# A change to a kernel

A Trainium2 kernel in raw Bass for eight cores. Each change is traced through the code before it is run; then its result is given, and at the end why.

## The inputs

From the reference program:

~~~python
kernel_name = 'mk_seq_preln_d1_jaxref_r8_b2f98b'
_drawn_inputs = setup_inputs
def setup_inputs(seed: int=0):
    np.random.seed(seed)
    _w = jnp.asarray
    def _L0_attn_setup():
        import jax, jax.numpy as jnp
        import numpy as np
        N_HEADS = 32
        ROPE_THETA = 10000.0
        def _rope_cos_sin(sl, head_dim, dtype):
            inv_freq = 1.0 / ROPE_THETA ** (jnp.arange(0, head_dim, 2, dtype=jnp.float32) / head_dim)
            pos = jnp.arange(sl, dtype=jnp.float32)
            freqs = pos[:, None] * inv_freq[None, :]
            emb = jnp.concatenate([freqs, freqs], axis=-1)
            return (jnp.cos(emb).astype(dtype), jnp.sin(emb).astype(dtype))
        def _rotate_half(x):
            h = x.shape[-1] // 2
            return jnp.concatenate([-x[..., h:], x[..., :h]], axis=-1)
        key = jax.random.key(seed)
        ks = jax.random.split(key, 5)
        bs, sl, hs = (2, 256, 512)
        scale = hs ** (-0.5)
        return {'hidden_states': jax.random.normal(ks[0], (bs, sl, hs), jnp.float32), 'wq': jax.random.normal(ks[1], (hs, hs), jnp.float32) * scale, 'wk': jax.random.normal(ks[2], (hs, hs), jnp.float32) * scale, 'wv': jax.random.normal(ks[3], (hs, hs), jnp.float32) * scale, 'wo': jax.random.normal(ks[4], (hs, hs), jnp.float32) * scale}
    _L0_attn_in = _L0_attn_setup()
    def _L0_ffn_setup():
        import jax, jax.numpy as jnp
        import numpy as np
        import math
        B, S, IN, OUT = (4, 256, 512, 512)
        E, R, K = (8, 64, 128)
        SCALE = 64.0 / 64.0
        MULTIPLIER = 1.0
        key = jax.random.key(seed)
        ks = jax.random.split(key, 6)
        return {'x': jax.random.normal(ks[0], (B, S, IN), jnp.float32), 'W_org': jax.random.normal(ks[1], (OUT, IN), jnp.float32) * 0.02, 'lora_down': jax.random.normal(ks[2], (E, IN, R), jnp.float32) * 0.02, 'lora_up': jax.random.normal(ks[3], (E, R, OUT), jnp.float32) * 0.02, 'lora_keys': jax.random.normal(ks[4], (E, K), jnp.float32), 'Wq': jax.random.normal(ks[5], (K, IN), jnp.float32) * 0.02}
    _L0_ffn_in = _L0_ffn_setup()
    _d = {'L0_attn_hidden_states': _L0_attn_in['hidden_states'], 'L0_attn_wq': _L0_attn_in['wq'], 'L0_attn_wk': _L0_attn_in['wk'], 'L0_attn_wv': _L0_attn_in['wv'], 'L0_attn_wo': _L0_attn_in['wo'], 'L0_ffn_W_org': _L0_ffn_in['W_org'], 'L0_ffn_lora_down': _L0_ffn_in['lora_down'], 'L0_ffn_lora_up': _L0_ffn_in['lora_up'], 'L0_ffn_lora_keys': _L0_ffn_in['lora_keys'], 'L0_ffn_Wq': _L0_ffn_in['Wq']}
    _x0 = _d['L0_attn_hidden_states']
    _d['L0_attn_hidden_states'] = jax.random.normal(jax.random.fold_in(jax.random.key(seed), 1), (2, 1024, 512), dtype=_x0.dtype)
    del _x0
    return _d
def setup_inputs(seed=0):
    import zlib
    import numpy as np
    out = dict(_drawn_inputs(seed))
    spreads = {}
    factors = {'L0_ffn_lora_keys': 23.6, 'L0_ffn_Wq': 27.221}
    for name, (base, spread) in spreads.items():
        noise = np.random.default_rng([zlib.crc32(name.encode()), seed]).standard_normal(out[name].shape)
        drawn = base * np.exp(spread * noise) if base else spread * noise
        out[name] = jnp.asarray(drawn.astype(out[name].dtype))
    for name, factor in factors.items():
        out[name] = (out[name] * factor).astype(out[name].dtype)
    return out
~~~

## The kernel

This version passes the check below. Parts that the changes do not touch are left out, as marked.

~~~python
from contextlib import ExitStack
import concourse.bass as bass
from concourse import mybir
ALU = mybir.AluOpType
ACT = mybir.ActivationFunctionType
AX = mybir.AxisListType
F32 = mybir.dt.float32
F32R = mybir.dt.float32r
BF16 = mybir.dt.bfloat16
P = 128
CORES = 8
HEADS = 32
THETA = 10000.0
EPS = 1e-5
EXPERTS, RANK, KEY = 8, 64, 128
EARLY_BLOCKS = {1: [(0, 0)], 2: [(0, 1)], 3: [(1, 0)], 4: [(1, 1)], 9: [(0, 2)], 10: [(1, 2)], 11: [(2, 0), (2, 1)]}
DMA = 16
def wait(eng, sem, value):
    if value > 0:
        eng.wait_ge(sem, value)
# ... lines 21 to 25 left out
        s.DC = dim // P
        s.CT = 512
        s.NC = seq // s.CT
        s.TT = s.CT // P
        s.KT = seq // P
        s.SG = HEADS // 16
        s.NU = 2 * s.SG
        s.GH = 4
        s.G = HEADS // s.GH
# ... lines 35 to 39 left out
MP = 2
RING = 3
def exact_product(pe, out, a_hi, a_lo, b_hi, b_lo, first, last, **how):
    pe.matmul(out, a_hi, b_hi, start=first, stop=False, **how)
    pe.matmul(out, a_hi, b_lo, start=False, stop=False, **how)
    return pe.matmul(out, a_lo, b_hi, start=False, stop=last, **how)
# ... lines 46 to 57 left out
class Stacks:
    def __init__(s, nc, z, sb, sem):
# ... lines 60 to 65 left out
        s.parts = {n: nc.dram_tensor(f"{n}_parts", [z.NC * z.G, 3, 2, z.HALF, z.GH, z.CT], BF16,
# ... lines 67 to 71 left out
    def load(s, sp, g, tc):
        z, par = s.z, g % RING
        own_q, own_k = (s.parts[n][g + tc * z.G].rearrange("s f e h t -> (s f e) (h t)") for n in "qk")
        row = 0
        for part, n in Q_RUNS:
# ... lines 77 to 79 left out
        row = 0
        for part, times in K_PARTS:
# ... lines 82 to 87 left out
class RowMax:
# ... lines 89 to 91 left out
        s.z, s.c, s.stacks = z, c, stacks
# ... lines 93 to 122 left out
        s.before = s.turn_at[0, z.NC - 1] + 1
# ... lines 124 to 132 left out
    def fill(s, pe, banks, lo, hi):
        z = s.z
        for k in range(lo, hi):
# ... lines 136 to 146 left out
            for j in range(heads):
                mm = pe.matmul(bank[:, j * width:(j + 1) * width], s.stacks.q[par][0:z.ROWS, qc, h0 + j, qt * P:(qt + 1) * P],
                               s.stacks.k[par][0:z.ROWS, kc, h0 + j, 0:width],
                               start=(j == 0), stop=(kc < qc), skip_group_check=True)
            if kc == qc:
                last_keys = bank[:, 0:heads * width].rearrange("p (h k) -> p h k", h=heads)[:, :, width - P:]
                after = s.c["causal"][:, :].rearrange("p (a k) -> p a k", a=1).broadcast_to([P, heads, P])
                mm = pe.matmul(last_keys, s.c["ident_b"][:, :], after, start=False, stop=True, skip_group_check=True)
            mm.then_inc(s.s_item, 1)
    def negate(s, dve, g, qc):
        base = MP * (s.z.NC * g + qc)
        m = s.top[:, g % 2, qc].rearrange("p h t -> p (h t)")
        part = [s.neg[:, qc, n].rearrange("p h t -> p (h t)") for n in range(MP)]
# ... lines 160 to 163 left out
    def take(s, dve, banks, lo, hi):
        z = s.z
        for k in range(lo, hi):
# ... lines 167 to 174 left out
            to = (s.top2[:, par] if kc < qc else s.top[:, par, qc])[:, h:h + heads, qt]
# ... lines 176 to 192 left out
class Values:
# ... lines 194 to 199 left out
    def copy(s, pool, g, chunk):
        z = s.z
        to = s.group[g % 2][:, chunk * z.TT:(chunk + 1) * z.TT, :, 0:z.HD]
        pool.tensor_copy(to.rearrange("p t h f -> p (t h) f"),
                         s.all[:, chunk, g].rearrange("p t (h f) -> p (t h) f", f=z.HD)).then_inc(s.s_group, 1)
    def residual(s):
        return s.all[:, :, :, :, :].rearrange("p c g t f -> p (c g t f)").rearrange("p (n d) -> p n d", n=s.z.KT)
class Finish:
    def __init__(s, nc, z, c, sb, sem):
        s.z, s.c = z, c
        s.LAST = z.G // 2 - 1
# ... lines 211 to 233 left out
        s.bounce = nc.dram_tensor("out_by_group", [z.G, z.GH, 2 * z.HD, z.S], F32, kind="Internal").ap()
        s.inverse = nc.dram_tensor("inverse_by_group", [z.G, z.GH, z.S], F32, kind="Internal").ap()
    def rows_out(s, sp, g):
        sp.wait_ge(s.s_raw, s.z.NC * (g + 1))
        sp.dma_start(s.bounce[g].rearrange("h r t -> (h r) t"),
                     s.raw[:, :, :].rearrange("p c t -> p (c t)")).then_inc(s.s_bounce, DMA)
    def sums_in(s, sp, g):
        z = s.z
        sp.wait_ge(s.s_bounce, DMA * (g + 1))
        wait(sp, s.s_back, DMA * g)
        sp.dma_start(s.sums[:, :], s.bounce[g][:, z.HD].rearrange("h (x y) -> h x y", x=P // z.GH)).then_inc(s.s_sums, DMA)
    def rows_in(s, sp, g):
        z, half = s.z, 64 * (g % 2)
        sp.wait_ge(s.s_bounce, DMA * (g + 1))
        wait(sp, s.s_div, g // 2)
        sp.dma_start(s.num[half:half + 64, :], s.bounce[g][:, 0:z.HD]).then_inc(s.s_num, DMA)
    def invert(s, dve, g):
        dve.wait_ge(s.s_sums, DMA * (g + 1))
        dve.reciprocal(s.sums[:, :], s.sums[:, :]).then_inc(s.s_inv, 1)
    def inverse_out(s, sp, g):
        sp.wait_ge(s.s_inv, g + 1)
        sp.dma_start(s.inverse[g].rearrange("h (x y) -> h x y", x=P // s.z.GH), s.sums[:, :]).then_inc(s.s_back, DMA)
    def inverse_in(s, sp, g):
        z, half = s.z, 64 * (g % 2)
        sp.wait_ge(s.s_back, DMA * (g + 1))
        one = s.inverse[g:g + 1].rearrange("a h t -> h a t").broadcast_to([z.GH, z.HD, z.S])
        sp.dma_start(s.inv[half:half + 64, :], one).then_inc(s.s_spread, DMA)
    def divide(s, eng, pair):
        eng.wait_ge(s.s_num, DMA * (2 * pair + 2))
        eng.wait_ge(s.s_spread, DMA * (2 * pair + 2))
        wait(eng, s.s_lo, pair)
        eng.tensor_tensor(s.attn[:, :], s.num[:, :], s.inv[:, :], ALU.mult).then_inc(s.s_div, 1)
    def upper(s, eng, copy, pair):
        eng.wait_ge(s.s_div, pair + 1)
        copy(s.hi[:, pair, :], s.attn[:, :]).then_inc(s.s_hi, 1)
    def lower(s, eng, pair):
        eng.wait_ge(s.s_hi, pair + 1)
        eng.tensor_tensor(s.lo[:, pair, :], s.attn[:, :], s.hi[:, pair, :].bitcast(F32), ALU.subtract).then_inc(s.s_lo, 1)
    def divide_first(s, dve):
        dve.wait_ge(s.s_num, DMA * (s.z.G - 1))
        dve.wait_ge(s.s_spread, DMA * (s.z.G - 1))
        dve.wait_ge(s.s_lo, s.LAST)
        dve.tensor_tensor(s.attn[0:64, :], s.num[0:64, :], s.inv[0:64, :], ALU.mult).then_inc(s.s_div, 1)
    def upper_first(s, dve):
        dve.wait_ge(s.s_div, s.LAST + 1)
        dve.tensor_copy(s.hi[0:64, s.LAST, :], s.attn[0:64, :]).then_inc(s.s_hi, 1)
    def lower_first(s, dve):
        dve.wait_ge(s.s_hi, s.LAST + 1)
        dve.tensor_tensor(s.lo[0:64, s.LAST, :], s.attn[0:64, :], s.hi[0:64, s.LAST, :].bitcast(F32),
                          ALU.subtract).then_inc(s.s_lo, 1)
    def turn_last(s, pe, chunk, bank):
        z = s.z
        pe.wait_ge(s.s_raw, z.NC * (z.G - 1) + chunk + 1)
        for t in range(z.TT):
            mm = pe.transpose(bank[:, t * P:(t + 1) * P], s.raw[:, chunk, t * P:(t + 1) * P], s.c["ident"][:, :])
        mm.then_inc(s.s_turned, 1)
    def divide_last(s, dve, chunk, bank):
# ... lines 291 to 295 left out
        wait(dve, s.s_rows, chunk)
        each = s.inv_last[:, :, :].rearrange("p t (h a) -> p (t h) a", a=1).broadcast_to([P, z.TT * z.GH, z.HD])
        dve.tensor_tensor(s.attn_last[:, :, :, :].rearrange("p t h f -> p (t h) f"),
                          rows[:, :, :, 0:z.HD].rearrange("p t h f -> p (t h) f"), each, ALU.mult).then_inc(s.s_last, 1)
    def turn_back(s, pe, chunk, bank):
        pe.wait_ge(s.s_last, chunk + 1)
        for t in range(s.z.TT):
            mm = pe.matmul(bank[64:, t * P:(t + 1) * P], s.attn_last[:, t].rearrange("p h f -> p (h f)"), s.c["ident"][:, :],
                           start=True, stop=True)
        mm.then_inc(s.s_rows, 1)
    def cols(s, chunk):
        return slice(chunk * s.z.CT, (chunk + 1) * s.z.CT)
    def upper_last(s, eng, copy, chunk, bank):
        eng.wait_ge(s.s_rows, chunk + 1)
        copy(s.hi[64:, s.LAST, s.cols(chunk)], bank[64:, :]).then_inc(s.s_hi, 1)
    def lower_last(s, dve, chunk, bank):
        cols = s.cols(chunk)
        dve.wait_ge(s.s_hi, s.LAST + chunk + 2)
        dve.tensor_tensor(s.lo[64:, s.LAST, cols], bank[64:, :], s.hi[64:, s.LAST, cols].bitcast(F32),
                          ALU.subtract).then_inc(s.s_lo, 1)
def project_tile(pe, z, c, finish, bank, n, blocks):
    cols = slice(n * P, (n + 1) * P)
    for k in blocks:
        pe.wait_ge(finish.s_lo, k + 1 + (n // z.TT + 1 if k == finish.LAST else 0))
        mm = exact_product(pe, bank, finish.hi[:, k, cols], finish.lo[:, k, cols], c["wo_hi"][:, k], c["wo_lo"][:, k],
                           k == 0, k == finish.LAST, skip_group_check=True)
    return mm
def layer_kernel(nc, z, x, w_in, rope, w_o, w_org, down_t, up, keys_t, wq, out):
    with ExitStack() as keep:
        def sb(name, shape, dt):
            return keep.enter_context(nc.sbuf_tensor(name, shape, dt))
        def sem(name):
            return keep.enter_context(nc.semaphore(name))
# ... lines 329 to 336 left out
        stacks = Stacks(nc, z, sb, sem)
        row_max = RowMax(nc, z, c, stacks, sb, sem)
        values = Values(z, sb, sem)
        project_phase(nc, z, c, x, w_in, rope, stacks, row_max, values)
# ... lines 341 to 343 left out
        for name in ("wo", "down"):
            for half in ("hi", "lo"):
                c[f"{name}_{half}"] = sb(f"{name}_{half}", [P, z.DC, z.D], F32R)
        finish = Finish(nc, z, c, sb, sem)
        stacks.third(sb)
        pairs = [keep.enter_context(nc.psum_tensor(f"bank_pair{n}", [P, 2, z.CT], F32)) for n in range(2)]
        singles = [keep.enter_context(nc.psum_tensor(f"bank{n}", [P, z.CT], F32)) for n in range(4, 8)]
        attention_phase(nc, z, c, x, (w_o, down_t, w_org, up, wq, keys_t), stacks, row_max, values, finish, pairs, singles)
        banks = [pair[:, n] for pair in pairs for n in range(2)] + [bank[:, :] for bank in singles]
        ffn_phase(nc, z, c, values, finish, banks, out)
def project_phase(nc, z, c, x, w_in, rope, stacks, row_max, values):
    NU = z.NU
    QKC = 2 * z.D
    with ExitStack() as ctx:
        def sb(name, shape, dt):
# ... lines 359 to 365 stand in the diff
        parts += [wraw[k][:, :].bitcast(BF16).rearrange("p (n e t) -> p n e t", n=3, e=2) for k in range(1, z.DC)]
        HOMES = len(parts)
        whi = sb("whi", [P, z.DC, 3 * z.D], F32R)
        wlo = sb("wlo", [P, z.DC, 3 * z.D], F32R)
        xhi = sb("xhi", [P, z.NC, z.DC, z.CT], F32R)
        xlo = sb("xlo", [P, z.NC, z.DC, z.CT], F32R)
        table = sb("table", [P, z.NC, 2, z.CT], F32)
        prod = sb("prod", [P, 2, 4, z.CT], F32)
        rot = sb("rot", [P, 2, 2, z.CT], F32)
        rest = wraw[0][:, 0:2 * z.CT].rearrange("p (e t) -> p e t", e=2)
        stats = sb("stats", [P, z.TT, 6], F32)
        mv = sb("mv", [P, z.TT, 2], F32)
        small = sb("small", [P, 4, z.TT], F32)
        pt = ctx.enter_context(nc.psum_tensor("pt", [P, 2, z.DC, P], F32))
        pu = ctx.enter_context(nc.psum_tensor("pu", [P, 2, 2, z.CT], F32))
        pv = ctx.enter_context(nc.psum_tensor("pv", [P, z.D], F32))
        spare = ctx.enter_context(nc.psum_tensor("spare_bank", [P, z.CT], F32))
        max_banks = [pt[:, n].rearrange("p k t -> p (k t)") for n in range(2)] + [spare[:, :]]
        s_wraw = [sem(f"wraw_loaded{n}") for n in range(3)]
        s_whi = sem("whi_ready")
        s_wlo = [sem(f"wlo_ready{n}") for n in range(3)]
        s_x = [sem(f"x_loaded{t}") for t in range(z.TT)]
        s_table = [sem(f"table_loaded{i}") for i in range(z.NC)]
        s_ln = sem("ln_small")
        s_sqrt = sem("sqrt_ready")
        s_xn = sem("xn_ready")
        s_tr = sem("transposed")
        s_xhi = sem("xhi_ready")
        s_xlo = sem("xlo_ready")
        s_unit = sem("unit_projected")
        s_v = sem("v_projected")
        s_vout = sem("v_stored")
        s_prod = sem("products_ready")
        s_rot = sem("rotated")
        s_p1 = sem("part1_ready")
        s_rest = sem("rest_ready")
        s_p2 = sem("part2_ready")
        s_p3 = sem("part3_ready")
# ... lines 404 to 422 stand in the diff
                dst = to[g:g + z.GH, part, half].rearrange("g e h t -> g (e h) t")
                eng.dma_start(dst, parts[n % HOMES][:, part, half, :]).then_inc(s_put[n % HOMES], DMA)
# ... lines 425 to 465 stand in the diff
            eng.wait_ge(s_whi, n * z.DC + k + 1)
            eng.tensor_tensor(wlo[:, k, cols], wraw[k][:, cols], whi[:, k, cols].bitcast(F32), ALU.subtract).then_inc(s_wlo[n], 1)
        def part3(eng, n):
            eng.wait_ge(s_p2, n + 1)
            eng.tensor_tensor(parts[n % HOMES][:, 2], rest[:, :, :], parts[n % HOMES][:, 1], ALU.subtract).then_inc(s_p3, 1)
        def turned(i, t):
            return pu[:, 1, t - 2].rearrange("p (k t) -> p k t", k=z.DC) if i == 0 and t > 1 else pt[:, t % 2]
        def x_tile(buf, i, t):
            return buf[:, i, :, t * P:(t + 1) * P]
        @block.gpsimd
        def _(pool):
            pool.memset(c["ident"][:, :], 0.0).then_inc(s_setup, 1)
            pool.memset(c["ident_b"][:, :], 0.0).then_inc(s_setup, 1)
            pool.memset(c["causal"][:, :], 0.0).then_inc(s_setup, 1)
            pool.wait_ge(s_setup, 3)
            for m in (c["ident"], c["ident_b"]):
                pool.affine_select(out=m[:, :], in_=m[:, :], compare_op=ALU.not_equal, fill=1.0, base=0,
# ... lines 483 to 504 stand in the diff
                        pool.wait_ge(s_wlo[section], z.DC)
                wait(pool, s_p3, n)
                pool.wait_ge(s_p1, n + 1)
                pool.tensor_tensor(rest[:, :, :], rot[:, n % 2], parts[n % HOMES][:, 0], ALU.subtract).then_inc(s_rest, 1)
                if n >= POOL_PART3:
                    part3(pool, n)
            for n in range(2):
                for k in range(z.DC):
                    split_rest(pool, n, k)
            for n in range(2):
                pool.memset(values.group[n][:, :, :, z.HD:], 1.0).then_inc(values.s_ones, 1)
# ... lines 516 to 525 stand in the diff
                pool.wait_ge(s_vout, z.TT * (chunk + 1))
                values.copy(pool, 0, chunk)
        @block.scalar
        def _(act):
            def root(i):
                act.wait_ge(s_ln, LN_STEPS * i + 3)
                act.activation(small[:, 1], small[:, 0], ACT.Sqrt, scale=0.25).then_inc(s_sqrt, 1)
# ... lines 533 to 552 stand in the diff
            def whole_hi(n, blocks=range(z.DC)):
                act.wait_ge(s_wraw[n], DMA * z.DC)
                for k in blocks:
                    act.copy(whi[:, k, SECTIONS[n]], wraw[k][:, SECTIONS[n]]).then_inc(s_whi, 1)
            root(0)
            whole_hi(0, range(2))
            for t in range(z.TT):
                upper(0, t)
                if t < 2:
                    whole_hi(0, [t + 2])
# ... lines 563 to 580 stand in the diff
                    row_max.load_rows(act, 0, 0)
            row_max.load_rows(act, 0, 1)
        @block.vector
        def _(dve):
            def ln_stats(i):
# ... lines 586 to 592 stand in the diff
                    ins = dve.bn_aggr(mv[:, t, :], stats[:, t, :])
                ins.then_inc(s_ln, 1)
                dve.wait_ge(s_ln, base + 2)
                dve.tensor_scalar(small[:, 0], mv[:, :, 1], EPS, None, ALU.add).then_inc(s_ln, 1)
            def ln_apply(i):
# ... lines 598 to 648 stand in the diff
            pe.wait_ge(c["s_const"], 3)
            def transpose(i, t):
                pe.wait_ge(s_xn, z.TT * i + t + 1)
                wait(pe, s_xlo, i * (z.TT + t - 1))
                for k in range(z.DC):
                    mm = pe.transpose(turned(i, t)[:, k, :], xn[:, t, k * P:(k + 1) * P], c["ident"][:, :])
                mm.then_inc(s_tr, 1)
            def first_half_unit(out, col):
                for k in range(z.DC):
                    pe.wait_ge(s_whi, k + 1)
                    pe.matmul(out, whi[:, k, col], xhi[:, 0, k], start=(k == 0), stop=False)
                for k in range(z.DC):
                    pe.wait_ge(s_wlo[0], k + 1)
                    pe.matmul(out, wlo[:, k, col], xhi[:, 0, k], start=False, stop=False)
                pe.wait_ge(s_xlo, z.TT)
# ... lines 664 to 691 stand in the diff
                    mm.then_inc(s_v, 1)
            def fill_maxima(lo, hi):
                for k in range(lo, hi):
                    if k == 0:
                        pe.wait_ge(s_xlo, z.KT)
                    row_max.fill(pe, max_banks, k, k + 1)
# ... lines 698 to 711 stand in the diff
            fill_maxima(MAX_CUTS[-1], row_max.before)
def attention_phase(nc, z, c, x, weights, stacks, row_max, values, finish, st, singles):
    STEPS = [(qc, kb) for qc in range(z.NC) for kb in range(z.TT * (qc + 1))]
    NS = len(STEPS)
    LAG = 2
    MASKED = [s for s, (qc, kb) in enumerate(STEPS) if kb >= z.TT * qc]
    WEIGHTS = ("wo", "down", "w_org", "up", "wq", "keys")
    def q0(step):
        qc, kb = STEPS[step]
        return max(0, kb - z.TT * qc) * P
    with ExitStack() as ctx:
        def sb(name, shape, dt):
            return ctx.enter_context(nc.sbuf_tensor(name, shape, dt))
        def sem(name):
            return ctx.enter_context(nc.semaphore(name))
        qs, ks = stacks.q, stacks.k
# ... lines 728 to 732 left out
        s_qk = stacks.s_qk
# ... lines 734 to 740 left out
        PAIRS_AHEAD = z.G // 2 - 2
        block = ctx.enter_context(nc.Block())
        def evacuate(eng, copy, g, qc):
            eng.wait_ge(s_pv, NS * g + (z.TT if qc == 0 else NS))
            wait(eng, finish.s_bounce, DMA * g)
            copy(finish.raw[:, qc, :], po[:, :]).then_inc(finish.s_raw, 1)
        @block.sync
        def _(sp):
            def load_stacks(g, tc):
                last_reader = NS - 1 if tc else NS - 1 - z.TT
                wait(sp, s_qk, 2 * (NS * (g - RING) + last_reader + 1))
                stacks.load(sp, g, tc)
            def load_residual():
                sp.wait_ge(values.s_group, z.NC * z.G)
                sp.dma_start(values.residual(), x.rearrange("(t p) d -> p t d", p=P)).then_inc(c["s_residual"], DMA)
            for g in range(z.G):
                if g == 0:
                    load_stacks(2, 0)
                if g + 2 < z.G:
                    load_stacks(g + 2, 1)
                if g == 0:
# ... lines 762 to 775 stand in the diff
            finish.rows_in(sp, z.G - 2)
            finish.inverse_in(sp, z.G - 2)
            load_residual()
        @block.gpsimd
        def _(pool):
            def mask(g, step):
                pool.wait_ge(s_exp, 2 * (NS * g + step) + 2)
                t = probs[step % RING][:, :, 0:P]
                pool.affine_select(out=t, in_=t, compare_op=ALU.is_ge, fill=0.0, base=0,
                                   pattern=[[0, z.GH], [1, P]], channel_multiplier=-1).then_inc(s_mask, 1)
            def split_rest(name, k):
                pool.wait_ge(s_hi, pieces.index((name, k)) + 1)
                pool.tensor_tensor(c[name + "_lo"][:, k], c[name][:, k], c[name + "_hi"][:, k].bitcast(F32),
                                   ALU.subtract).then_inc(s_lo, 1)
            pool.memset(stacks.k[2][z.ROWS:, :, :, :], 1.0).then_inc(stacks.s_ones, 1)
            pool.wait_ge(stacks.s_ones, 3)
            for g in range(z.G):
                pair = (g - 4) // 2
                for step in range(NS):
                    if step in MASKED:
                        mask(g, step)
                    if step == 3 and g + 1 < z.G:
                        wait(pool, s_pv, NS * g)
                        for chunk in range(z.NC):
                            values.copy(pool, g + 1, chunk)
                    if step == 4 and g % 2 == 0 and 0 <= pair < PAIRS_AHEAD:
                        finish.divide(pool, pair)
                    if step == 6 and g % 2 == 0 and 0 <= pair < PAIRS_AHEAD:
                        finish.lower(pool, pair)
                    if step == 4:
                        for name, k in SPLIT.get(g, ()):
                            split_rest(name, k)
        @block.scalar
        def _(act):
            def exps(g, step, pair):
                n = NS * g + step
                w = z.CT - q0(step)
                wait(act, s_pv, n - RING + 1)
# ... lines 814 to 816 left out
            for g in range(z.G):
                pair = (g - 4) // 2
                for step in range(NS):
                    if step == z.TT + LAG and g < z.G - 1:
                        evacuate(act, act.copy, g, 0)
                    exps(g, step, 0)
                    if step == LAG and 0 < g < z.G - 1:
                        evacuate(act, act.copy, g - 1, 1)
# ... lines 825 to 827 left out
                    if step == 5 and g % 2 == 0 and 0 <= pair < PAIRS_AHEAD:
                        finish.upper(act, act.copy, pair)
                    if step == 3 and g in SPLIT:
                        act.wait_ge(c["s_weights"], DMA * len(WEIGHTS))
                        for name, k in SPLIT[g]:
                            act.copy(c[name + "_hi"][:, k], c[name][:, k]).then_inc(s_hi, 1)
            evacuate(act, act.copy, z.G - 1, 1)
        @block.vector
        def _(dve):
            for g in range(z.G):
                for step in range(NS):
                    row_max.take(dve, max_banks, *row_max.slot(g, step))
                    if step == 8 and 0 < g < z.G - 1:
                        finish.invert(dve, g - 1)
            evacuate(dve, dve.tensor_copy, z.G - 2, 1)
            finish.divide(dve, PAIRS_AHEAD)
            finish.upper(dve, dve.tensor_copy, PAIRS_AHEAD)
            finish.lower(dve, PAIRS_AHEAD)
            finish.invert(dve, z.G - 2)
            evacuate(dve, dve.tensor_copy, z.G - 1, 0)
# ... lines 848 to 854 left out
        def _(pe):
            def scores(g, step, pair):
                n = NS * g + step
                qc, kb = STEPS[step]
                if kb == 0 and pair == 0:
                    pe.wait_ge(row_max.s_rows[qc], DMA * (g + 1))
                wait(pe, s_exp, 2 * n + pair - 1)
                for h in (2 * pair, 2 * pair + 1):
                    mm = pe.matmul(st[pair][:, h % 2, 0:z.CT - q0(step)],
                                   ks[g % RING][0:z.ROWS + MP, kb // z.TT, h, kb % z.TT * P:(kb % z.TT + 1) * P],
                                   qs[g % RING][0:z.ROWS + MP, qc, h, q0(step):], start=True, stop=True)
                mm.then_inc(s_qk, 1)
            def weigh(g, step):
# ... lines 868 to 872 left out
                if kb == 0:
                    wait(pe, finish.s_raw, z.NC * g + qc)
                    if qc == 0:
                        pe.wait_ge(values.s_group, z.NC * (g + 1))
                for h in range(z.GH):
                    mm = pe.matmul(po[32 * h:32 * h + 32, q0(step):], vg[g % 2][:, kb, h, :],
                                   probs[step % RING][:, h, 0:z.CT - q0(step)],
                                   start=(kb == 0), stop=(kb == z.TT * (qc + 1) - 1))
                mm.then_inc(s_pv, 1)
            def fill_up(step):
# ... lines 883 to 886 left out
                for n, k in EARLY_BLOCKS.get(step, ()):
                    if k == 0:
                        pe.wait_ge(row_max.s_taken, len(row_max.items))
                        if early[n] is turned:
                            pe.wait_ge(finish.s_lo, finish.LAST + 2)
                    project_tile(pe, z, c, finish, early[n][:, :], n, [k])
            pe.wait_ge(values.s_ones, 2)
            pe.wait_ge(stacks.s_ones, 2)
            for g in range(z.G):
# ... lines 896 to 913 left out
def ffn_phase(nc, z, c, values, finish, bank, out):
    ER = z.ER
    NT = z.KT
    BT = z.TT
# ... lines 918 to 920 left out
    with ExitStack() as ctx:
        def sb(name, shape, dt):
            return ctx.enter_context(nc.sbuf_tensor(name, shape, dt))
        def sem(name):
            return ctx.enter_context(nc.semaphore(name))
# ... lines 926 to 931 left out
        xn, ot, w_t = c["wo"], c["down"][:, 0:z.NC, :], c["down"][:, z.NC, :]
        stats = sb("stats2", [P, NT, 6], F32)
        mv = sb("mv2", [P, NT, 2], F32)
        small = sb("small2", [P, 4, NT], F32)
# ... lines 936 to 944 left out
        py = [bank[n] for n in (7, 5, 6, 4, 2, 3, 0, 1)]
# ... lines 946 to 957 left out
        s_xn = sem("xn2_ready")
        s_tr = sem("transposed2")
        s_xhi = sem("x2t_hi_ready")
        s_xlo = sem("x2t_lo_ready")
# ... lines 962 to 971 left out
        s_wlo = sem("w_ffn_lo_ready")
# ... lines 973 to 987 left out
        def _(sp):
# ... lines 989 to 993 left out
        def _(pool):
            pool.memset(ones[:, :], 1.0).then_inc(s_ones, 1)
        @block.scalar
        def _(act):
# ... lines 998 to 1003 left out
            def sum_tokens(n):
                for k in range(z.DC):
                    ins = act.activation(tile(xt_lo, n)[:, k], turns[n % BT][:, k], ACT.Copy, accum_out=tile_sums[:, k, n:n + 1])
# ... lines 1007 to 1031 left out
        def _(dve):
            def add(n):
# ... lines 1034 to 1036 left out
                ins = dve.bn_stats(stats[:, n, :], row_tile(n))
                if any(n == tiles[-1] for tiles in BATCHES):
                    ins.then_inc(s_ln, 1)
            def variance(b):
                dve.wait_ge(s_ln, LN_STEPS * b + 1)
                for n in BATCHES[b]:
                    ins = dve.bn_aggr(mv[:, n, :], stats[:, n, :])
# ... lines 1044 to 1052 left out
            def lower(n):
                dve.wait_ge(s_xhi, n + 1)
                if n < LATE:
                    dve.wait_ge(s_part, n + 1)
                dve.tensor_tensor(tile(xt_lo, n), turns[n % BT], tile(xt_hi, n).bitcast(F32),
                                  ALU.subtract).then_inc(s_xlo, 1)
# ... lines 1059 to 1111 left out
            for k in range(z.DC):
                cols = slice(k * P, (k + 1) * P)
# ... lines 1114 to 1120 left out
        def _(pe):
# ... lines 1122 to 1126 left out
            def transpose(n):
                pe.wait_ge(s_xn, n + 1)
                wait(pe, s_xlo, n - BT + 1)
                for k in range(z.DC):
                    mm = pe.transpose(turns[n % BT][:, k, :], xn[:, n % BT, k * P:(k + 1) * P], c["ident"][:, :])
                mm.then_inc(s_tr, 1)
# ... lines 1133 to 1144 left out
            for k in range(z.DC):
                mm = pe.matmul(pm[:, k * EXPERTS:(k + 1) * EXPERTS], c["wq"][:, 0, k * P:(k + 1) * P], c["keys"][:, 0, :],
# ... lines 1147 to 1155 left out
            for n in range(LATE, NT):
                pe.wait_ge(s_xn, n + 1)
                for k in range(z.DC):
                    mm = pe.matmul(psum[:, k:k + 1], xn[:, n % BT, k * P:(k + 1) * P], ones_column,
# ... lines 1160 to 1163 left out
            for k in range(z.DC):
                mm = pe.matmul(scores, total[:, k:k + 1], gate_w[:, k], start=(k == 0), stop=(k == z.DC - 1))
# ... lines 1166 to 1171 left out
            for r in range(ER):
                pe.wait_ge(s_ulo, r + 1)
                mm = exact_product(pe, pd, up_hi[:, r], up_lo[:, r], down[0][:, r], down[1][:, r], r == 0, r == ER - 1)
# ... lines 1175 to 1179 left out
            for chunk, cols in enumerate(HALVES):
                for k in range(z.DC):
                    if chunk == 0:
                        pe.wait_ge(s_wlo, k + 1)
                    mm = exact_product(pe, pout[chunk], wf_hi[:, k], wf_lo[:, k], xt_hi[:, k, cols], xt_lo[:, k, cols],
# ... lines 1185 to 1231 left out
~~~

## The check

Each version is built for the chip and then run in the instruction-level simulator with its race detector on. The run must end, and the outputs must be finite and agree with the reference within bounds. A version can fail by a data race, a semaphore race, a deadlock, NaN or inf, wrong values, a read of memory that it has not written, or a refusal by the build. The simulator fills memory that was never written with NaN and refuses most reads of bytes that still belong to an earlier tile.

## Change 1, to the kernel above

~~~diff
--- before.py
+++ after.py
@@ -359,7 +359,8 @@
             return ctx.enter_context(nc.sbuf_tensor(name, shape, dt))
         def sem(name):
             return ctx.enter_context(nc.semaphore(name))
-        xin = stacks.q[0][:, :, :, :].rearrange("p c h t -> p (c h t)").bitcast(F32).rearrange("p (t d) -> p t d", t=z.TT)
+        xin = [stacks.q[i][:, :, :, :].rearrange("p c h t -> p (c h t)").bitcast(F32).rearrange("p (t d) -> p t d", t=z.TT)
+               for i in range(z.NC)]
         xn = stacks.k[0][:, :, :, :].rearrange("p c h t -> p (c h t)").bitcast(F32).rearrange("p (t d) -> p t d", t=z.TT)
         wraw = [sb(f"w_in{k}", [P, 3 * z.D], F32) for k in range(z.DC)]
         parts = [sb(f"parts{n}", [P, 3, 2, z.CT], BF16) for n in range(2)]
@@ -404,19 +405,21 @@
         s_put = [sem(f"parts_stored{n}") for n in range(HOMES)]
         s_setup = sem("pool_setup")
         LN_STEPS = 3 + NEWTON_STEPS
-        POOL_PART3 = NU * z.NC - 2
         SECTIONS = [slice(n * z.D, (n + 1) * z.D) for n in range(3)]
-        ORDER = [(0, 1, 2, 3), (0, 2, 1, 3)]
-        SOON = NU + 1
+        UNITS = [(i, u) for first in range(z.SG) for i in range(z.NC) for u in range(first, NU, z.SG)]
+        LAST = len(UNITS) - 1
+        SOON = NU - 1
+        POOL_PART3 = LAST - 1
+        V_BLOCKS = {1: [1], 2: [2], 3: [3, 0]}
         CUTS = z.KT * z.DC
-        EARLY_CUTS = CUTS // 2
+        EARLY_CUTS = CUTS // 4
         MAX_CUTS = [(row_max.turn_at[0, 0] - 5) * max(0, n - EARLY_CUTS) // (CUTS - EARLY_CUTS) for n in range(CUTS + 1)]
         block = ctx.enter_context(nc.Block())
         v_banks = [pv[:, :]] + [pu[:, n // 2, n % 2, :] for n in range(4)]
         def v_bank(n):
             return v_banks[n % len(v_banks)]
-        def store_part(eng, i, p, part):
-            n, u = NU * i + p, ORDER[i][p]
+        def store_part(eng, n, part):
+            i, u = UNITS[n]
             to = stacks.parts["qk"[u // z.SG]]
             g = i * z.G + u % z.SG * z.GH
             for half in range(2):
@@ -425,41 +428,44 @@
         @block.sync
         def _(sp):
             def load_x(i):
-                wait(sp, s_xn, z.TT * i)
                 for t in range(z.TT):
                     row = i * z.CT + t * P
-                    sp.dma_start(xin[:, t, :], x[row:row + P, :]).then_inc(s_x[t], DMA)
-            def store_parts(i, p):
-                n = NU * i + p
+                    sp.dma_start(xin[i][:, t, :], x[row:row + P, :]).then_inc(s_x[t], DMA)
+            def load_w(n):
+                for k in range(z.DC):
+                    sp.dma_start(wraw[k][:, SECTIONS[n]], w_in[k * P:(k + 1) * P, SECTIONS[n]]).then_inc(s_wraw[n], DMA)
+            def load_table(i):
+                sp.dma_start(table[:, i], rope[i]).then_inc(s_table[i], DMA)
+            def store_parts(n):
                 sp.wait_ge(s_p2, n + 1)
-                store_part(sp, i, p, 1)
+                store_part(sp, n, 1)
                 sp.wait_ge(s_p3, n + 1)
-                store_part(sp, i, p, 2)
+                store_part(sp, n, 2)
             def load_first_stacks(g, tc):
                 sp.wait_ge(s_xn, z.KT)
                 sp.wait_ge(s_tr, z.KT)
-                first = [NU * tc + p for p in range(NU) if ORDER[tc][p] % z.SG == 0]
-                for n in first:
+                for n in range(NU // z.SG * tc, NU // z.SG * (tc + 1)):
                     sp.wait_ge(s_put[n % HOMES], 6 * DMA * (n // HOMES + 1))
                 stacks.load(sp, g, tc)
             load_x(0)
-            for n, cols in enumerate(SECTIONS):
-                for k in range(z.DC):
-                    sp.dma_start(wraw[k][:, cols], w_in[k * P:(k + 1) * P, cols]).then_inc(s_wraw[n], DMA)
-                if n < z.NC:
-                    sp.dma_start(table[:, n], rope[n]).then_inc(s_table[n], DMA)
+            load_w(0)
+            load_table(0)
+            load_w(1)
             load_x(1)
-            for p in range(NU):
-                store_parts(0, p)
-            store_parts(1, 0)
+            load_table(1)
+            load_w(2)
+            for n in range(NU - 1):
+                store_parts(n)
             load_first_stacks(0, 0)
-            store_parts(1, 1)
+            store_parts(NU - 1)
             load_first_stacks(0, 1)
+            store_parts(NU)
             load_first_stacks(1, 0)
-            store_parts(1, 2)
-            store_parts(1, 3)
+            store_parts(NU + 1)
             load_first_stacks(1, 1)
-            for n in range(NU * z.NC - HOMES, NU * z.NC):
+            for n in range(NU + 2, len(UNITS)):
+                store_parts(n)
+            for n in range(len(UNITS) - HOMES, len(UNITS)):
                 sp.wait_ge(s_put[n % HOMES], 6 * DMA * (n // HOMES + 1))
         def split_rest(eng, n, k):
             cols = SECTIONS[n]
@@ -483,22 +489,14 @@
                                    pattern=[[-1, P]], channel_multiplier=1).then_inc(c["s_const"], 1)
             pool.affine_select(out=c["causal"][:, :], in_=c["causal"][:, :], compare_op=ALU.is_ge, fill=-3e38,
                                base=0, pattern=[[-1, P]], channel_multiplier=1).then_inc(c["s_const"], 1)
-            def rotate(i):
-                for u in range(NU):
-                    n = NU * i + u
-                    pr, ro = prod[:, u % 2], rot[:, u % 2]
-                    wait(pool, s_p1, n - 1)
-                    wait(pool, s_rest, n - 1)
-                    pool.wait_ge(s_prod, 2 * n + 1)
-                    pool.tensor_tensor(ro[:, 0], pr[:, 0], pr[:, 1], ALU.subtract).then_inc(s_rot, 1)
-                    pool.wait_ge(s_prod, 2 * n + 2)
-                    pool.tensor_tensor(ro[:, 1], pr[:, 2], pr[:, 3], ALU.add).then_inc(s_rot, 1)
-                    if n and n - 1 != SOON:
-                        rest_of(n - 1)
-                    if n == SOON:
-                        rest_of(n)
-                if i == z.NC - 1:
-                    rest_of(NU * z.NC - 1)
+            def rotate(n):
+                pr, ro = prod[:, n % 2], rot[:, n % 2]
+                wait(pool, s_p1, n - 1)
+                wait(pool, s_rest, n - 1)
+                pool.wait_ge(s_prod, 2 * n + 1)
+                pool.tensor_tensor(ro[:, 0], pr[:, 0], pr[:, 1], ALU.subtract).then_inc(s_rot, 1)
+                pool.wait_ge(s_prod, 2 * n + 2)
+                pool.tensor_tensor(ro[:, 1], pr[:, 2], pr[:, 3], ALU.add).then_inc(s_rot, 1)
             def rest_of(n):
                 if n == 0:
                     for section in range(2):
@@ -516,10 +514,15 @@
             pool.wait_ge(values.s_ones, 2)
             pool.memset(stacks.k[1][z.ROWS:, :, :, :], 1.0).then_inc(stacks.s_ones, 1)
             pool.wait_ge(stacks.s_ones, 1)
-            rotate(0)
-            rotate(1)
+            for n in range(len(UNITS)):
+                rotate(n)
+                if n and n - 1 != SOON:
+                    rest_of(n - 1)
+                if n == SOON:
+                    rest_of(n)
+            rest_of(LAST)
             pool.wait_ge(s_tr, z.KT)
-            pool.wait_ge(s_p3, NU * z.NC)
+            pool.wait_ge(s_p3, len(UNITS))
             pool.memset(stacks.k[0][z.ROWS:, :, :, :], 1.0).then_inc(stacks.s_ones, 1)
             pool.wait_ge(stacks.s_ones, 2)
             for chunk in range(z.NC):
@@ -533,20 +536,20 @@
             def upper(i, t):
                 act.wait_ge(s_tr, z.TT * i + t + 1)
                 act.copy(x_tile(xhi, i, t), turned(i, t)).then_inc(s_xhi, 1)
-            def part1(i, u):
-                n = NU * i + u
+            def part1(n):
                 wait(act, s_put[n % HOMES], 6 * DMA * (n // HOMES))
-                if n == 2:
-                    for section in range(3):
+                if 2 <= n < HOMES:
+                    for section in range(2):
                         act.wait_ge(s_wlo[section], z.DC)
+                    act.wait_ge(s_wlo[2], n - 1)
                 act.wait_ge(s_rot, 2 * n + 2)
                 act.copy(parts[n % HOMES][:, 0], rot[:, n % 2]).then_inc(s_p1, 1)
-            def part2(i, u):
-                act.wait_ge(s_rest, NU * i + u + 1)
-                act.copy(parts[(NU * i + u) % HOMES][:, 1], rest[:, :, :]).then_inc(s_p2, 1)
-            def store_first_part(i, u):
-                act.wait_ge(s_p1, NU * i + u + 1)
-                store_part(act, i, u, 0)
+            def part2(n):
+                act.wait_ge(s_rest, n + 1)
+                act.copy(parts[n % HOMES][:, 1], rest[:, :, :]).then_inc(s_p2, 1)
+            def store_first_part(n):
+                act.wait_ge(s_p1, n + 1)
+                store_part(act, n, 0)
             def store_v(n):
                 act.wait_ge(s_v, n + 1)
                 act.copy(values.all[:, n // z.TT, :, n % z.TT, :], v_bank(n).rearrange("p (g f) -> p g f", g=z.G)).then_inc(s_vout, 1)
@@ -563,18 +566,17 @@
             whole_hi(1)
             root(1)
             whole_hi(2)
-            for i in range(z.NC):
-                for p in range(NU):
-                    if i == 0 and p in (1, 2):
-                        upper(1, 2 * p - 2)
-                        upper(1, 2 * p - 1)
-                    part1(i, p)
-                    if NU * i + p and NU * i + p - 1 != SOON:
-                        part2(i, p - 1)
-                    if NU * i + p == SOON:
-                        part2(i, p)
-                    store_first_part(i, p)
-            part2(z.NC - 1, NU - 1)
+            for n in range(len(UNITS)):
+                if n < 2:
+                    upper(1, 2 * n)
+                    upper(1, 2 * n + 1)
+                part1(n)
+                if n and n - 1 != SOON:
+                    part2(n - 1)
+                if n == SOON:
+                    part2(n)
+                store_first_part(n)
+            part2(LAST)
             for n in range(z.KT):
                 store_v(n)
                 if n == z.KT - 2:
@@ -586,7 +588,7 @@
                 base = LN_STEPS * i
                 for t in range(z.TT):
                     dve.wait_ge(s_x[t], DMA * (i + 1))
-                    ins = dve.bn_stats(stats[:, t, :], xin[:, t, :])
+                    ins = dve.bn_stats(stats[:, t, :], xin[i][:, t, :])
                 ins.then_inc(s_ln, 1)
                 dve.wait_ge(s_ln, base + 1)
                 for t in range(z.TT):
@@ -598,51 +600,45 @@
                 rsqrt_newton(dve, [small[:, n] for n in range(4)], s_ln, LN_STEPS * i + 3, s_sqrt, i + 1)
                 wait(dve, s_tr, z.TT * i)
                 for t in range(z.TT):
-                    dve.tensor_scalar(xn[:, t, :], xin[:, t, :], mv[:, t, 0:1], small[:, 3, t:t + 1],
+                    dve.tensor_scalar(xn[:, t, :], xin[i][:, t, :], mv[:, t, 0:1], small[:, 3, t:t + 1],
                                       ALU.subtract, ALU.mult).then_inc(s_xn, 1)
             def lower(i, t):
                 dve.wait_ge(s_xhi, z.TT * i + t + 1)
                 dve.tensor_tensor(x_tile(xlo, i, t), turned(i, t), x_tile(xhi, i, t).bitcast(F32),
                                   ALU.subtract).then_inc(s_xlo, 1)
-            def products(i, u, half):
-                n = NU * i + u
-                a, b = pu[:, u % 2, 0, :], pu[:, u % 2, 1, :]
-                if half == 0:
-                    dve.wait_ge(s_unit, n + 1)
-                    wait(dve, s_rot, 2 * n - 2)
-                    dve.tensor_tensor(prod[:, u % 2, 0], a, table[:, i, 0], ALU.mult)
-                    dve.tensor_tensor(prod[:, u % 2, 1], b, table[:, i, 1], ALU.mult).then_inc(s_prod, 1)
-                else:
-                    dve.tensor_tensor(prod[:, u % 2, 2], b, table[:, i, 0], ALU.mult)
-                    dve.tensor_tensor(prod[:, u % 2, 3], a, table[:, i, 1], ALU.mult).then_inc(s_prod, 1)
-            def units(i, first=0):
-                dve.wait_ge(s_table[i], DMA)
-                for u in range(first, NU):
-                    products(i, u, 0)
-                    products(i, u, 1)
-                    if i == 0 and u in (1, 2):
-                        lower(1, 2 * u - 2)
-                        lower(1, 2 * u - 1)
-                    if (i, u) == (0, 1):
-                        for k in range(z.DC):
-                            split_rest(dve, 2, k)
-                    n = NU * i + u
-                    if 2 <= n <= SOON:
-                        part3(dve, n - 2)
-                    if n == SOON:
-                        part3(dve, n - 1)
-                        part3(dve, n)
+            def products(n):
+                i, to = UNITS[n][0], prod[:, n % 2]
+                a, b = pu[:, n % 2, 0, :], pu[:, n % 2, 1, :]
+                dve.wait_ge(s_unit, n + 1)
+                wait(dve, s_rot, 2 * n - 2)
+                dve.tensor_tensor(to[:, 0], a, table[:, i, 0], ALU.mult)
+                dve.tensor_tensor(to[:, 1], b, table[:, i, 1], ALU.mult).then_inc(s_prod, 1)
+                dve.tensor_tensor(to[:, 2], b, table[:, i, 0], ALU.mult)
+                dve.tensor_tensor(to[:, 3], a, table[:, i, 1], ALU.mult).then_inc(s_prod, 1)
             ln_stats(0)
             ln_apply(0)
             for t in range(z.TT):
                 lower(0, t)
             ln_stats(1)
             dve.wait_ge(s_table[0], DMA)
-            products(0, 0, 0)
-            products(0, 0, 1)
+            products(0)
             ln_apply(1)
-            units(0, first=1)
-            units(1)
+            lower(1, 0)
+            lower(1, 1)
+            for n in range(1, len(UNITS)):
+                if n == 2:
+                    dve.wait_ge(s_table[1], DMA)
+                products(n)
+                if n == 1:
+                    lower(1, 2)
+                    lower(1, 3)
+                for k in V_BLOCKS.get(n, ()):
+                    split_rest(dve, 2, k)
+                if 2 <= n <= SOON or n > SOON + 2:
+                    part3(dve, n - 2)
+                if n == SOON:
+                    part3(dve, n - 1)
+                    part3(dve, n)
             row_max.take(dve, max_banks, 0, row_max.before)
         @block.tensor
         def _(pe):
@@ -664,28 +660,30 @@
                 for k in range(z.DC):
                     mm = pe.matmul(out, whi[:, k, col], xlo[:, 0, k], start=False, stop=(k == z.DC - 1))
                 return mm
-            def unit(i, p):
-                n, u = NU * i + p, ORDER[i][p]
+            def unit(n):
+                i, u = UNITS[n]
                 wait(pe, s_prod, 2 * n - 2)
+                if n == z.NC:
+                    pe.wait_ge(s_xlo, z.KT)
                 for half in range(2):
                     col = slice(u * 2 * P + half * P, u * 2 * P + (half + 1) * P)
                     if n == 0 and half == 0:
                         mm = first_half_unit(pu[:, 0, 0, :], col)
                         continue
                     for k in range(z.DC):
-                        if i == 0 and half == 0 and u % z.SG == 0:
-                            pe.wait_ge(s_wlo[u // z.SG], k + 1)
-                        mm = exact_product(pe, pu[:, p % 2, half, :], whi[:, k, col], wlo[:, k, col],
+                        if n < 2 and half == 0:
+                            pe.wait_ge(s_wlo[n], k + 1)
+                        mm = exact_product(pe, pu[:, n % 2, half, :], whi[:, k, col], wlo[:, k, col],
                                            xhi[:, i, k], xlo[:, i, k], k == 0, k == z.DC - 1)
                 mm.then_inc(s_unit, 1)
             def project_v(n, k):
                 i, t = divmod(n, z.TT)
                 if k == 0 and 0 < n < len(v_banks):
-                    pe.wait_ge(s_prod, 2 * (NU * z.NC - 2 + (n - 1) // 2 + 1))
+                    pe.wait_ge(s_prod, 2 * (LAST + (n - 1) // 2))
                 elif k == 0 and n:
                     pe.wait_ge(s_vout, n - len(v_banks) + 1)
                 if n == 0:
-                    pe.wait_ge(s_wlo[2], k + 1)
+                    pe.wait_ge(s_wlo[2], z.DC)
                 mm = exact_product(pe, v_bank(n), x_tile(xhi, i, t)[:, k], x_tile(xlo, i, t)[:, k],
                                    whi[:, k, QKC:], wlo[:, k, QKC:], k == 0, k == z.DC - 1)
                 if k == z.DC - 1:
@@ -698,14 +696,11 @@
             for t in range(z.TT):
                 transpose(0, t)
             pe.wait_ge(s_xhi, z.TT)
-            for i in range(z.NC):
-                if i > 0:
-                    pe.wait_ge(s_xlo, z.TT * (i + 1))
-                for p in range(NU):
-                    unit(i, p)
-                    if i == 0 and p in (1, 2):
-                        transpose(1, 2 * p - 2)
-                        transpose(1, 2 * p - 1)
+            for n in range(len(UNITS)):
+                unit(n)
+                if n < 2:
+                    transpose(1, 2 * n)
+                    transpose(1, 2 * n + 1)
             for cut in range(CUTS):
                 project_v(cut // z.DC, cut % z.DC)
                 fill_maxima(MAX_CUTS[cut], MAX_CUTS[cut + 1])
@@ -762,14 +757,18 @@
                     sp.wait_ge(row_max.s_rows[1], DMA)
                     for name, src in zip(WEIGHTS, weights):
                         sp.dma_start(c[name][:, :, :], src.rearrange("(a p) n -> p a n", p=P)).then_inc(c["s_weights"], DMA)
-                if g > 1:
+                if 1 < g < z.G - 1:
                     finish.inverse_out(sp, g - 2)
                 if g > 0:
                     finish.rows_out(sp, g - 1)
                     finish.sums_in(sp, g - 1)
-                if g > 1:
+                if 1 < g < z.G - 1:
                     finish.rows_in(sp, g - 2)
                     finish.inverse_in(sp, g - 2)
+                if g == z.G - 2:
+                    finish.inverse_out(sp, g - 1)
+                    finish.rows_in(sp, g - 1)
+                    finish.inverse_in(sp, g - 1)
                 if g + 3 < z.G:
                     load_stacks(g + 3, 0)
             finish.inverse_out(sp, z.G - 2)
~~~

### Trace

1. Hunks, in order (NC=2, TT=4, KT=8, DC=4, SG=2, NU=4, G=8, GH=4).
   - `xin` becomes a list: `xin[0]` over `stacks.q[0]`, `xin[1]` over `stacks.q[1]`.
   - The unit list becomes `UNITS`; `SOON`, `POOL_PART3`, `V_BLOCKS` and `EARLY_CUTS` are set anew; `store_part` takes n.
   - SP: `load_x` loses its wait on `s_xn`; loads, stores and first stack loads are reordered.
   - Pool: `rotate(n)` and `rest_of` are driven by one loop.
   - ACT: `part1` waits on `s_wlo[2]` at n-1 for n in 2..4; `upper(1, ·)` moves earlier.
   - DVE: `products(n)`, `lower(1, ·)`, split of section 2 by `V_BLOCKS`, and `part3` positions.
   - PE: `unit(n)`, transposes after units 0 and 1, `project_v` waits.
   - Attention SP: the inverse/rows sequence for group 5 moves from g=7 to g=6.

2. Constants. `UNITS` = (0,0),(0,2),(1,0),(1,2),(0,1),(0,3),(1,1),(1,3). `LAST`=7, `SOON`=3, `POOL_PART3`=6. `parts` has 2 tensors plus `wraw[1..3]`, so `HOMES`=5. `store_part` yields g = i*8 + (u%2)*4, as before. Nothing is missing or doubled.

3. `xin[1]`. Does anything else touch `q[1]` meanwhile? A 2×4×512 BF16 tile is 8192 bytes per partition, which is 4×512 F32, so the view fits. DVE reads it in `bn_stats` and `tensor_scalar`. The overwrite is `stacks.load(sp, 1, tc)`, behind `sp.wait_ge(s_xn, z.KT)`, and `s_xn`=8 only after the last read. Closed. The memset on `k[1]` is a different tensor.

4. `load_x` and `s_x`. The old line `wait(sp, s_xn, z.TT * i)` held the second load until all four normalised tiles of chunk 0 were written. The remaining lines are `sp.dma_start(xin[i][:, t, :], ...).then_inc(s_x[t], DMA)` for i=0 and i=1, on the same four semaphores. Between `load_x(0)` and `load_x(1)` SP runs `load_w(0)`, `load_table(0)` and `load_w(1)`, none of which contains a wait. So for each t two DMAs can be in flight, each raising `s_x[t]` by 16. The separate destination removes the buffer hazard; does it remove the semaphore hazard? DVE waits `dve.wait_ge(s_x[t], DMA * (i + 1))`: for i=0 this is 16, out of a possible 32.

5. Could queue order save it? The Trainium skill's DMA page says completion is not FIFO per issuing engine, and that with two in-flight DMAs on one semaphore, a wait for the first's total can pass on the second's early engine completions. A mix such as 12 increments from chunk 0 and 4 from chunk 1 satisfies 16 while part of `xin[0][:, t]` is missing. Nothing makes SP wait for DVE before issuing `load_x(1)`. The eight w_in DMAs and the table DMA in between give distance in time, not an ordering. The suspicion does not close: the wait at 16 can be met by different increments.

6. Do the other shared load semaphores have the same shape? `s_wraw[n]` is waited at `DMA * z.DC`, the full total of its section. `s_table[i]` has one DMA each. `s_put[h]` is waited at 96 before home h is refilled, by `wait(act, s_put[n % HOMES], ...)`, so its partial totals are safe. Only `s_x` is exposed.

7. `wraw` homes. Does `part1(2)` overwrite raw weights still to be read? `V_BLOCKS` splits section 2 in order 1,2,3,0. `part1(2)` needs count 1, block 1, its home `wraw[1]`; `part1(3)` needs 2, `wraw[2]`; `part1(4)` needs 3, `wraw[3]`. Sections 0 and 1 are waited at `z.DC`. `rest` covers columns 0..1023 of `wraw[0]` only, so the late block 0 (columns 1024..1535) is untouched. Closed.

8. Part order. DVE does part3(0) at n=2, part3(1), (2), (3) at n=3, part3(4) at n=6, part3(5) at n=7; Pool does 6 and 7. All eight occur once. At n=3: ACT's part2(2) gives `s_p2`=3, DVE's part3(2) gives `s_p3`=3, Pool's rest_of(3) runs, ACT's part2(3) follows, then DVE's part3(3). No cycle. `rest_of(6)` waits `s_p3`≥6, so Pool's increment comes after DVE's last. For `rotate(5)`, `s_rest`≥4 is met by rest_of(0..3) already issued. Closed.

9. Start-up chain. PE does unit(0), then transposes (1,0),(1,1), which need `s_xn`≥6 from `ln_apply(1)`, after `products(0)`, which needs only unit(0). ACT's uppers precede part1(0); DVE's lowers follow. PE's transpose(1,2) needs `s_xlo`≥5, from `lower(1, 0)`. Unit(2) waits `s_xlo`≥8, and DVE reaches `lower(1, 3)` after products(1), without needing unit(2). No cycle.

10. PSUM and operands. unit(n) waits 2n-2 on `s_prod`, which frees `pu[:, n%2]`. unit(1) overwrites chunk 0's turned tiles after `s_xlo`≥TT in `first_half_unit`. `products(2)` follows the wait on `s_table[1]`. `project_v(1)` waits 14 and `project_v(3)` waits 16, the same values as before. Closed.

11. Stack loads. tc=0 waits units 0,1 and tc=1 waits units 2,3, which are exactly those with u even, covering groups 0..3. `store_parts` for each precedes its load. `EARLY_CUTS`=8 moves maxima earlier; the waits inside `fill` that guard stacks and banks are left out.

12. Attention. At g=6 SP issues `inverse_out(sp, 5)`, waiting `s_inv`≥6 from DVE's `invert(5)` at g=6, step 8, fed by `sums_in(5)` just issued. `rows_in(5)` waits `s_div`≥2 from Pool at g=6, step 4, which of the rows and inverses needs only those of groups 0..3. At g=7 rows_out(6) and sums_in(6) follow, with `s_back`≥96 waited. No cycle and each group once.

13. Weighing. The later hunks keep their counts. The fault found is in the first instructions: `load_x(1)` is unordered against the waits at 16 on `s_x[t]`, so increments of two DMAs can meet one wait. A race detector need not see stale data to report it. The missed ordering would also be a data race on `xin[0]`, but its source is the ambiguous semaphore wait. The forecast is a semaphore race on `s_x`. The remaining doubt is whether the detector takes two DMAs of one queue as completing in order.

Verdict before the run: it fails with a semaphore race (chance of passing: 10 in 100).

### Result

The version failed with a semaphore race.

~~~text
SemaphoreRace: SP (I-65) increments semaphore 126:x_loaded0 from 16 to 32 and is not ordered after DVE (I-414)'s wait for it >= 16, which can be met by SP (I-52) (incremented it to 16) and also by this update: on hardware the wait may pass after either.
~~~

## Trying a fix

Steps 4 and 5 found this fault: SP (I-52) is chunk 0's load and SP (I-65) chunk 1's, both on x_loaded0, and DVE (I-414) waits for 16. Each load in flight needs its own semaphore; restoring the `s_xn` wait would undo the early second load.

~~~diff
--- before.py
+++ after.py
@@ -386,5 +386,5 @@
         s_whi = sem("whi_ready")
         s_wlo = [sem(f"wlo_ready{n}") for n in range(3)]
-        s_x = [sem(f"x_loaded{t}") for t in range(z.TT)]
+        s_x = [sem(f"x_loaded{t}") for t in range(z.KT)]
         s_table = [sem(f"table_loaded{i}") for i in range(z.NC)]
         s_ln = sem("ln_small")
@@ -431,5 +431,5 @@
                 for t in range(z.TT):
                     row = i * z.CT + t * P
-                    sp.dma_start(xin[i][:, t, :], x[row:row + P, :]).then_inc(s_x[t], DMA)
+                    sp.dma_start(xin[i][:, t, :], x[row:row + P, :]).then_inc(s_x[z.TT * i + t], DMA)
             def load_w(n):
                 for k in range(z.DC):
@@ -588,5 +588,5 @@
                 base = LN_STEPS * i
                 for t in range(z.TT):
-                    dve.wait_ge(s_x[t], DMA * (i + 1))
+                    dve.wait_ge(s_x[z.TT * i + t], DMA)
                     ins = dve.bn_stats(stats[:, t, :], xin[i][:, t, :])
                 ins.then_inc(s_ln, 1)
~~~

Each of the eight semaphores now receives 16 from one DMA and is waited for at 16, so no other load can meet the wait. Four more semaphores are needed; with x_loaded0 numbered 126, the limit of 256 likely leaves room. The larger risk is a second fault in the reordered units, stack loads or group 5 transfers that the first one hid, though the printed counts recount cleanly. Chance of passing: 85 in 100.

The patched version passed the check.

The run confirms that with one load per semaphore the check finds no fault in the waits on `s_x`, and that four more semaphores fit; it was not run on a chip. The patch cures the fault, adds no wait and gives up none of the change. "Each load in flight needs its own semaphore" is too wide: `load_w` puts four loads on one `s_wraw[n]`, safely, since its wait is for all 64. No other printed place needs mending.

## Why change 1 failed

The rule, from the Trainium skill's DMA page, is that with two DMAs in flight on one semaphore the later one's early engine increments can fill the earlier one's count. Before the change, `wait(sp, s_xn, z.TT * i)` held chunk 1's loads until DVE had passed its chunk 0 waits. On a chip `bn_stats` could read a tile of `xin[0]` before it had fully landed.

The trace in hindsight. The forecast was right, and steps 4 and 5 decided it. Step 10's counts hold on a recount: the new `2 * (LAST + (n - 1) // 2)` gives 14 and 16 for n = 1 and n = 3, and the old expression with NU*NC = 8 gives 2*(6+0+1) = 14 and 2*(6+1+1) = 16.

Step 11 leans on left-out lines of `fill`. The result settles step 13's doubt: for a wait on a semaphore that both raise, the detector does not take two DMAs in flight on one queue as completing in order. The patched version's pass also shows that the parts covered by steps 7 to 12 hid no second fault that the check catches.

To carry over. When a change gives a second load its own buffer and drops the wait that held it back, check whether that wait also kept two DMAs off one semaphore; if so, either order the later DMA's issue after the wait, or after the increments that the wait counts, or put loads that are waited for separately on separate semaphores. Loads that one wait takes together, at their full total, may share one.
